# A change to a kernel

A Trainium2 kernel in Tile for eight cores. Each change is traced through the code before it is run; then its result is given, and at the end why.

## The inputs

From the reference program:

~~~python
kernel_name = 'mk_flamingo_gated_d2_seqx_r4_b24d50'
~~~

The reference program's inputs, by name, type and shape, before any split over the cores:

~~~text
x: bfloat16 [8, 112, 1024]
ctx_4096: bfloat16 [8, 375, 1024]
g_xattn: bfloat16 [2]
g_ffn: bfloat16 [2]
L0_xattn_Wq: bfloat16 [1024, 4096]
L0_xattn_Wk: bfloat16 [1024, 1024]
L0_xattn_Wv: bfloat16 [1024, 1024]
L0_xattn_Wo: bfloat16 [4096, 1024]
L0_xattn_q_norm_w: bfloat16 [128]
L0_xattn_k_norm_w: bfloat16 [128]
L0_ffn_weight: bfloat16 [1024, 1024]
L1_xattn_Wq: bfloat16 [1536, 1024]
L1_xattn_Wk: bfloat16 [384, 1024]
L1_xattn_Wv: bfloat16 [384, 1024]
L1_xattn_Wo: bfloat16 [1024, 1536]
L1_ffn_A: bfloat16 [8, 16, 1024]
L1_ffn_B: bfloat16 [8, 1024, 16]
L1_ffn_Wr: bfloat16 [8, 1024]
L1_ffn_br: bfloat16 [8]
~~~

## The kernel

This version passes the check below.

~~~python
import concourse.bass as bass
from concourse import mybir
from concourse.kernels.custom_comms.operand import get_peer_info
from concourse.libnrt import ArmIdentity
from concourse.masks import make_identity
AF = mybir.ActivationFunctionType
ALU = mybir.AluOpType
AX = mybir.AxisListType
BF = mybir.dt.bfloat16
F32 = mybir.dt.float32
L0 = 16
X0 = 128
NQ = 112
NC_ = 375
NKV = NQ + NC_
D = 1024
G0 = 8
HD1 = 96
def input_shard_spec():
    b = ("core_a", "core_b", "hbm")
    return {"x": (b, None, None), "ctx_4096": (b, None, None)}
def _bcast_rows(ap, parts, n, offset=0):
    return bass.AP(tensor=ap.tensor, offset=ap.offset + offset, ap=[[0, parts], [1, n]])
def kernel(tc, ins, outs):
    nc = tc.nc
    x = ins["x"][0]
    ctx = ins["ctx_4096"][0]
    out = outs[0]
    v, s, t, gp, sp = nc.vector, nc.scalar, nc.tensor, nc.gpsimd, nc.sync
    with tc.sbuf_pool(name="const", bufs=1) as cp, \
         tc.sbuf_pool(name="w", bufs=1) as wp, \
         tc.sbuf_pool(name="act", bufs=1) as ap_, \
         tc.sbuf_pool(name="ring", bufs=2) as rp, \
         tc.psum_pool(name="ps", bufs=1) as pp:
        def psum(tag, bufs, shape=(128, 512), dt=F32, name=None):
            return pp.tile(list(shape), dt, tag=tag, bufs=bufs, name=name or tag)
        sched = tc.manual_schedule(engines={mybir.EngineType.PE, mybir.EngineType.DVE, mybir.EngineType.SP, mybir.EngineType.Pool, mybir.EngineType.Activation})
        sched.__enter__()
        sync_dep = mybir.DependencyInfo(mybir.DependencyClass.Sync, mybir.DependencyReason.DATA)
        wq_hist = []
        def wload(out_, in_, lag=3):
            d = gp.dma_start(out=out_, in_=in_)
            if len(wq_hist) >= lag:
                tc.add_manual_dep(d.ins, wq_hist[-lag].ins.name, sync_dep, reason="bound the queued weight traffic")
            wq_hist.append(d)
        RB = 12
        def wtile(shape, name, dt=BF):
            return wp.tile(shape, dt, tag="w0", bufs=RB, name=name)
        xT = ap_.tile([128, 8, NQ], BF, name="xT")
        hT = ap_.tile([128, 8, 512], BF, name="hT")
        xtail = ap_.tile([128, 8, 16], BF, name="xtail")
        sp.dma_start_transpose(out=hT[:, :, 128:496], in_=ctx[0:368, :])
        sp.dma_start_transpose(out=xT[:], in_=x[:, :])
        sp.dma_start_transpose(out=xtail[:], in_=ctx[359:375, :])
        g4 = cp.tile([128, 4], BF, name="g4")
        s.dma_start(out=g4[:, 0:2], in_=_bcast_rows(ins["g_xattn"][:], 128, 2))
        s.dma_start(out=g4[:, 2:4], in_=_bcast_rows(ins["g_ffn"][:], 128, 2))
        qkw = cp.tile([128, 2], BF, name="qkw")
        brb = cp.tile([NQ, 8], BF, name="brb")
        wr = cp.tile([8, D], BF, name="wr")
        wk_src = ins["L0_xattn_Wk"].rearrange("(k p) n -> p k n", p=128)
        wk0 = []
        for c in range(2):
            w_ = wtile([128, 8, 512], "wk0")
            for e in range(2):
                wload(w_[:, :, 256 * e:256 * e + 256], wk_src[:, :, 512 * c + 256 * e:512 * c + 256 * e + 256], lag=8)
            wk0.append(w_)
            if c == 0:
                gp.dma_start(out=qkw[:, 0:1], in_=ins["L0_xattn_q_norm_w"][:].rearrange("(p o) -> p o", o=1))
                gp.dma_start(out=qkw[:, 1:2], in_=ins["L0_xattn_k_norm_w"][:].rearrange("(p o) -> p o", o=1))
        wq_src = ins["L0_xattn_Wq"].rearrange("(k p) n -> p k n", p=128)
        wo_src = ins["L0_xattn_Wo"].rearrange("(c p) n -> p c n", p=128)
        wqs, wos = {}, {}
        def load_wq(g):
            wq = wqs[g] = wtile([128, 8, 512], "wq")
            for e in range(2):
                wload(wq[:, :, 256 * e:256 * e + 256], wq_src[:, :, 512 * g + 256 * e:512 * g + 256 * e + 256])
        def load_wo(g):
            wo = wos[g] = wtile([128, 4, D], "wo")
            for e in range(2):
                wload(wo[:, 2 * e:2 * e + 2, :], wo_src[:, 4 * g + 2 * e:4 * g + 2 * e + 2, :])
        ident = cp.tile([128, 128], BF, name="ident")
        make_identity(nc, ident[:])
        load_wq(0)
        wv0 = []
        wv_src = ins["L0_xattn_Wv"].rearrange("(k p) n -> p k n", p=128)
        for c in range(2):
            w_ = wtile([128, 8, 512], "wv0")
            for e in range(2):
                wload(w_[:, :, 256 * e:256 * e + 256], wv_src[:, :, 512 * c + 256 * e:512 * c + 256 * e + 256])
            wv0.append(w_)
            if c == 0:
                load_wq(1)
                load_wo(0)
        ones_mean = cp.tile([128, 128], BF, name="ones_mean")
        v.memset(ones_mean[:], 1.0 / D)
        ones = cp.tile([128, 128], BF, name="ones")
        v.memset(ones[:], 1.0)
        eps = cp.tile([128, 3], F32, name="eps")
        v.memset(eps[:, 0:1], 1e-5)
        v.memset(eps[:, 1:2], 1e-6)
        v.memset(eps[:, 2:3], 128.0 * 1e-6)
        tg = cp.tile([128, 4], F32, name="tg")
        s.activation(out=tg[:], in_=g4[:], func=AF.Tanh)
        s.preload_act_table_set("natural_log_exp_and_others")
        tg16 = cp.tile([128, 1], F32, name="tg16")
        wqk = cp.tile([128, 1], F32, name="wqk")
        identf = cp.tile([128, 128], F32, name="identf")
        P = [cp.tile([NQ, 4, 512], BF, name=f"P{i}") for i in range(3)]
        for p_ in P:
            v.memset(p_[:, :, 0:L0], 0.0)
            v.memset(p_[:, :, L0 + NKV:512], 0.0)
        v.memset(hT[:, :, 0:L0], 0.0)
        h1 = ap_.tile([128, 8, 128], BF, name="h1")
        v.memset(h1[:, :, 0:L0], 0.0)
        class LayerNorm:
            def mean(self, src, tag):
                mp = psum(tag, 1, name="mp")
                for k in range(8):
                    t.matmul(mp[:, 0:NQ], ones_mean[:], src[:, k, :], start=k == 0, stop=k == 7)
                self.xc = rp.tile([128, 8, NQ], BF, tag="xc", bufs=1, name="xc")
                v.tensor_tensor(out=self.xc[:], in0=src[:], in1=mp[:, 0:NQ].unsqueeze(1).broadcast_to([128, 8, NQ]), op=ALU.subtract)
                self.sq = rp.tile([128, 8, NQ], BF, tag="sq", bufs=1, name="sq")
                s.activation(out=self.sq[:], in_=self.xc[:], func=AF.Square)
            def var(self, tag):
                vp = psum(tag, 1, name="vp")
                for k in range(8):
                    t.matmul(vp[:, 0:NQ], ones_mean[:], self.sq[:, k, :], start=k == 0, stop=k == 7)
                lnv = rp.tile([128, NQ], F32, tag="lnv", bufs=1, name="lnv")
                s.activation(out=lnv[:], in_=vp[:, 0:NQ], func=AF.Ln, bias=eps[:, 0:1])
                self.rstd = rp.tile([128, NQ], F32, tag="rstd", bufs=1, name="rstd")
                s.activation(out=self.rstd[:], in_=lnv[:], func=AF.Exp, scale=-0.5)
            def normed(self, dst):
                v.tensor_tensor(out=dst, in0=self.xc[:], in1=self.rstd[:].unsqueeze(1).broadcast_to([128, 8, NQ]), op=ALU.mult)
        filler = []
        def fill(ns):
            while filler and ns > 0:
                cost, fn = filler.pop(0)
                fn()
                ns -= cost
        KT = ap_.tile([128, 8, 512], BF, tag="kvA", name="KT")
        V0 = ap_.tile([128, 4, D], BF, tag="kvB", name="V0")
        kps, ksqs = {}, {}
        def k_ctx(h):
            kp = kps[h] = psum("sc", 3, name="kp") if h % 5 < 3 else psum("o", 2, name="kp")
            for k in range(8):
                t.matmul(kp[:, NQ:NKV], wk0[h // 4][:, k, 128 * (h % 4):128 * (h % 4) + 128], hT[:, k, X0:L0 + NKV], start=k == 0, stop=k == 7)
        def k_lat(h):
            kp = kps[h]
            for k in range(8):
                t.matmul(kp[:, 0:NQ], wk0[h // 4][:, k, 128 * (h % 4):128 * (h % 4) + 128], hT[:, k, L0:X0], start=k == 0, stop=k == 7)
            ksq = ksqs[h] = rp.tile([128, NKV], BF, tag="ksq", name="ksq")
            s.activation(out=ksq[:], in_=kp[:, 0:NKV], func=AF.Square)
        def k_norm(h):
            kp = kps[h]
            ss = psum(("av", "fl")[h % 2], 1, name="ss")
            t.matmul(ss[:, 0:NKV], ones[:], ksqs[h][:], start=True, stop=True)
            rk = rp.tile([128, NKV], F32, tag="rk", name="rk")
            s.activation(out=rk[:], in_=ss[:, 0:NKV], func=AF.Ln, scale=1.0 / 128.0, bias=eps[:, 1:2])
            s.activation(out=rk[:], in_=rk[:], func=AF.Exp, scale=-0.5)
            v.scalar_tensor_tensor(out=KT[:, h, 0:NKV], in0=kp[:, 0:NKV], scalar=wqk[:], in1=rk[:], op0=ALU.mult, op1=ALU.mult)
        def queue_proj(cost, mm, evac, tag="fl", bufs=1):
            box = []
            def step(k):
                if k == 0:
                    box.append(psum(tag, bufs, name="flp"))
                mm(box[0], k)
                if k == 7:
                    evac(box[0])
            for k in range(8):
                filler.append((cost, lambda k=k: step(k)))
        tok = lambda j: slice(128 * j, min(128 * j + 128, L0 + NKV))
        rows_of = lambda j: min(128, L0 + NKV - 128 * j)
        def q_v0(j, c, tag, bufs):
            rows = rows_of(j)
            def mm(p_, k):
                t.matmul(p_[0:rows, :], hT[:, k, tok(j)], wv0[c][:, k, :], start=k == 0, stop=k == 7)
            def evac(p_):
                if c == 0:
                    v.tensor_copy(out=V0[0:rows, j, 0:512], in_=p_[0:rows, :])
                else:
                    s.copy(out=V0[0:rows, j, 512:1024], in_=p_[0:rows, :])
            queue_proj(263, mm, evac, tag, bufs)
        QTs, rqs, PTs = {}, {}, {}
        qps, qsqs, smx, ATs = {}, {}, {}, {}
        def q_proj(g, half):
            wq = wqs[g]
            if half == 0:
                qps[g] = psum("q", 1, name="qp")
            qp = qps[g]
            for h in (2 * half, 2 * half + 1):
                for k in range(8):
                    t.matmul(qp[:, NQ * h:NQ * h + NQ], wq[:, k, 128 * h:128 * h + 128], hT[:, k, L0:X0], start=k == 0, stop=k == 7)
            if half == 1:
                qsq = qsqs[g] = rp.tile([128, 4 * NQ], BF, tag="qsq", name="qsq")
                s.activation(out=qsq[:], in_=qp[:, 0:4 * NQ], func=AF.Square)
                QT = QTs[g] = rp.tile([128, 4 * NQ], BF, tag="QT", name="QT")
                v.tensor_copy(out=QT[:], in_=qp[:, 0:4 * NQ])
        def q_norm(g):
            qsq = qsqs[g]
            qn = psum("av", 1, name="qn")
            for h in range(4):
                t.matmul(qn[0:NQ, h:h + 1], qsq[:, NQ * h:NQ * h + NQ], ones[:, 0:1], start=True, stop=True)
            lnq = rp.tile([NQ, 4], F32, tag="lnq", name="lnq")
            s.activation(out=lnq[:], in_=qn[0:NQ, 0:4], func=AF.Ln, bias=eps[0:NQ, 2:3])
            rq = rqs[g] = rp.tile([NQ, 4], F32, tag="rq", name="rq")
            s.activation(out=rq[:], in_=lnq[:], func=AF.Exp, scale=-0.5)
        def sm_tiles(key):
            smx[key] = [rp.tile([NQ, 4], F32, tag=n, name=n) for n in ("mx", "nb", "sm", "ri")]
        keys = slice(L0, L0 + NKV)
        def score0(g, h):
            if h == 0:
                sm_tiles(g)
            mx, nb, sm, ri = smx[g]
            Pt, sca = P[g % 3], rqs[g][:, h:h + 1]
            sc = psum("sc", 3, name="sc")
            t.matmul(sc[0:NQ, 0:NKV], QTs[g][:, NQ * h:NQ * h + NQ], KT[:, g, 0:NKV], start=True, stop=True)
            v.tensor_reduce(out=mx[:, h:h + 1], in_=sc[0:NQ, 0:NKV], op=ALU.max, axis=AX.X)
            v.tensor_scalar(out=nb[:, h:h + 1], in0=mx[:, h:h + 1], scalar1=sca, scalar2=-1.0, op0=ALU.mult, op1=ALU.mult)
            s.activation(out=Pt[:, h, keys], in_=sc[0:NQ, 0:NKV], func=AF.Exp, bias=nb[:, h:h + 1], scale=sca, accum_out=sm[:, h:h + 1])
        def norm0(g, h):
            _, _, sm, ri = smx[g]
            Pt = P[g % 3]
            v.reciprocal(out=ri[:, h:h + 1], in_=sm[:, h:h + 1])
            v.tensor_scalar(out=Pt[:, h, keys], in0=Pt[:, h, keys], scalar1=ri[:, h:h + 1], scalar2=None, op0=ALU.mult)
            if h == 3:
                PT = PTs[g] = rp.tile([128, 16, NQ], BF, tag="PT", bufs=2, name="PT")
                sp.dma_start_transpose(out=PT[:], in_=Pt[:].rearrange("p h c -> p (h c)"))
        def attend(g):
            PTv = PTs[g][:].rearrange("p (h j) q -> p j h q", j=4)
            av = psum("av", 1, name="av")
            for j in range(4):
                rows = rows_of(j)
                t.matmul(av[:, 0:4 * NQ].rearrange("p (h q) -> p h q", h=4), V0[0:rows, j, 128 * g:128 * g + 128], PTv[0:rows, j], start=j == 0, stop=j == 3)
            AT = ATs[g] = rp.tile([128, 4 * NQ], BF, tag="AT", name="AT")
            s.copy(out=AT[:], in_=av[:, 0:4 * NQ])
        def o_mm(g, h, n):
            o_ = (oA, oB)[n // 4]
            t.matmul(o_[:, NQ * (n % 4):NQ * (n % 4) + NQ], wos[g][:, h, 128 * n:128 * n + 128], ATs[g][:, NQ * h:NQ * h + NQ],
                     start=(g == 0 and h == 0 and n % 4 == 0), stop=(g == G0 - 1 and h == 3), skip_group_check=True)
        def o_proj(g, half):
            for h in (2 * half, 2 * half + 1):
                for n in range(8):
                    o_mm(g, h, n)
        LAG = 2
        wk1 = wp.tile([128, 8, 384], BF, name="wk1")
        wv1 = wp.tile([128, 8, 384], BF, name="wv1")
        load_wo(1)
        for g in range(2, G0):
            load_wq(g)
            load_wo(g)
        wf = []
        wf_src = ins["L0_ffn_weight"].rearrange("(k p) n -> p k n", p=128)
        for c in range(2):
            w_ = wtile([128, 8, 512], "wf")
            for e in range(2):
                wload(w_[:, :, 256 * e:256 * e + 256], wf_src[:, :, 512 * c + 256 * e:512 * c + 256 * e + 256])
            wf.append(w_)
        gp.dma_start(out=brb[:], in_=_bcast_rows(ins["L1_ffn_br"][:], NQ, 8))
        gp.dma_start(out=wr[:], in_=ins["L1_ffn_Wr"][:, :])
        KT1 = ap_.tile([HD1, 4, NKV], BF, name="KT1")
        V1 = ap_.tile([128, 4, 384], BF, name="V1")
        def q_k1(h, tag="fl", bufs=1):
            def mm(p_, k):
                t.matmul(p_[0:HD1, 0:NC_], wk1[:, k, HD1 * h:HD1 * h + HD1], hT[:, k, X0:L0 + NKV], start=k == 0, stop=k == 7)
            def evac(p_):
                s.copy(out=KT1[:, h, NQ:NKV], in_=p_[0:HD1, 0:NC_])
            queue_proj(193, mm, evac, tag, bufs)
        def q_v1(j, tag="fl", bufs=1):
            rows = rows_of(j)
            def mm(p_, k):
                t.matmul(p_[0:rows, 0:384], hT[:, k, tok(j)], wv1[:, k, :], start=k == 0, stop=k == 7)
            def evac(p_):
                s.copy(out=V1[0:rows, j, :], in_=p_[0:rows, 0:384])
            queue_proj(198, mm, evac, tag, bufs)
        for j in range(4):
            q_v0(j, 0, *(("fl", 1) if j == 2 else ("o", 2)))
        for j in range(4):
            q_v0(j, 1, "fl", 1)
        ln0 = LayerNorm()
        ln0_mean = ln0.mean
        v.tensor_copy(out=hT[:, :, 496:503], in_=xtail[:, :, 9:16])
        k_ctx(0)
        ln0.mean(xT, "q")
        k_ctx(1)
        ln0.var("q")
        ln0.normed(hT[:, :, L0:X0])
        v.tensor_tensor(out=wqk[:], in0=qkw[:, 0:1], in1=qkw[:, 1:2], op=ALU.mult)
        v.tensor_scalar(out=tg16[:], in0=tg[:, 3:4], scalar1=16.0, scalar2=None, op0=ALU.mult)
        for h in range(8):
            if h < 6:
                k_ctx(h + 2)
            k_lat(h)
            if h > 0:
                k_norm(h - 1)
        v.tensor_copy(out=identf[:], in_=ident[:])
        q_proj(0, 0)
        k_norm(7)
        q_proj(0, 1)
        fill(1050)
        q_norm(0)
        fill(1050)
        budget = {0: (1050, 2100), 1: (2100, 1050), 2: (1050, 1050), 3: (1050, 1050), 4: (1050, 1050), 5: (1050, 1050), 6: (772, 772), 7: (772, 772)}
        for g in range(G0):
            if g == 6:
                q_k1(0)
                q_k1(1)
                q_k1(2, "sc", 3)
                q_k1(3, "sc", 3)
                for j in range(1, 4):
                    q_v1(j, "sc", 3)
            score0(g, 0)
            score0(g, 1)
            norm0(g, 0)
            fill(budget[g][0])
            if g < G0 - 1:
                q_proj(g + 1, 0)
            if g >= LAG:
                attend(g - LAG)
            score0(g, 2)
            norm0(g, 1)
            if g < G0 - 1:
                q_proj(g + 1, 1)
            score0(g, 3)
            norm0(g, 2)
            fill(budget[g][1])
            if g == LAG:
                oA = psum("o", 2, name="oA")
                oB = psum("o", 2, name="oB")
            if g >= LAG:
                o_proj(g - LAG, 0)
            if g < G0 - 1:
                q_norm(g + 1)
            norm0(g, 3)
            if g >= LAG:
                o_proj(g - LAG, 1)
            if g == 4:
                sp.dma_start_transpose(out=wk1[:], in_=ins["L1_xattn_Wk"][:, :])
            if g == 5:
                sp.dma_start_transpose(out=wv1[:], in_=ins["L1_xattn_Wv"][:, :])
        attend(G0 - 2)
        fill(8 * 193)
        o_proj(G0 - 2, 0)
        o_proj(G0 - 2, 1)
        attend(G0 - 1)
        fill(8 * 193)
        for p in range(2):
            for h in range(4):
                for n in range(4 * p, 4 * p + 4):
                    o_mm(G0 - 1, h, n)
        wa = wp.tile([128, 8, 144], BF, name="wa")
        sp.dma_start_transpose(out=wa[:, :, 0:128], in_=ins["L1_ffn_A"].rearrange("h r d -> (h r) d"))
        wq1 = []
        for c in range(4):
            w_ = wtile([128, 8, 384], "wq1")
            sp.dma_start_transpose(out=w_[:], in_=ins["L1_xattn_Wq"][384 * c:384 * c + 384, :])
            wq1.append(w_)
        wo1 = []
        for c in range(3):
            w_ = wtile([128, 4, D], "wo1")
            sp.dma_start_transpose(out=w_[:], in_=ins["L1_xattn_Wo"][:, 512 * c:512 * c + 512])
            wo1.append(w_)
        bl = wp.tile([128, 8, 8, 16], BF, name="bl")
        for c in range(8):
            gp.dma_start(out=bl[:, c], in_=ins["L1_ffn_B"][:, 128 * c:128 * c + 128, :].rearrange("h o r -> o h r"))
        x1b = ap_.tile([128, 8, NQ], BF, name="x1b")
        x1f = ap_.tile([128, 8, NQ], F32, name="x1f")
        x2b = ap_.tile([128, 8, NQ], BF, name="x2b")
        x2f = ap_.tile([128, 8, NQ], F32, name="x2f")
        halves = lambda a, b: [(p_[:, 0:4 * NQ].rearrange("p (n q) -> p n q", n=4), slice(4 * i, 4 * i + 4)) for i, p_ in enumerate((a, b))]
        for pv, sl in halves(oA, oB):
            v.scalar_tensor_tensor(out=x1b[:, sl, :], in0=pv, scalar=tg[:, 0:1], in1=xT[:, sl, :], op0=ALU.mult, op1=ALU.add)
        fill(700)
        l1 = LayerNorm()
        l1.mean(x1b, "q")
        for pv, sl in halves(oA, oB):
            v.scalar_tensor_tensor(out=x1f[:, sl, :], in0=pv, scalar=tg[:, 0:1], in1=xT[:, sl, :], op0=ALU.mult, op1=ALU.add)
        fill(1400)
        wrp = psum("av", 1, shape=(128, 8, 8), dt=BF, name="wrp")
        for k in range(8):
            t.transpose(wrp[:, k, :], wr[:, 128 * k:128 * k + 128], ident[0:8, 0:8])
        v.tensor_copy(out=wa[:, :, 128:136], in_=wrp[:])
        fA = psum("o", 2, name="fA")
        fB = psum("o", 2, name="fB")
        def ffn0(n):
            f_ = (fA, fB)[n // 4]
            for k in range(8):
                t.matmul(f_[:, NQ * (n % 4):NQ * (n % 4) + NQ], wf[n // 4][:, k, 128 * (n % 4):128 * (n % 4) + 128], l1.xc[:, k, :], start=k == 0, stop=k == 7)
        ffn0(0)
        ffn0(1)
        ffn0(2)
        l1.var("q")
        rs = rp.tile([128, NQ], F32, name="rs")
        v.tensor_scalar(out=rs[:], in0=l1.rstd[:], scalar1=tg[:, 2:3], scalar2=None, op0=ALU.mult)
        csp = psum("av", 1, name="csp")
        for k in range(8):
            t.matmul(csp[:, 0:136], ones_mean[:], wa[:, k, 0:136], start=k == 0, stop=k == 7)
        wac = wp.tile([128, 8, 136], BF, name="wac")
        v.tensor_tensor(out=wac[:], in0=wa[:, :, 0:136], in1=csp[:, 0:136].unsqueeze(1).broadcast_to([128, 8, 136]), op=ALU.subtract)
        for n in range(3, 8):
            ffn0(n)
        for pv, sl in halves(fA, fB):
            v.tensor_tensor(out=x2f[:, sl, :], in0=pv, in1=rs[:].unsqueeze(1).broadcast_to([128, 4, NQ]), op=ALU.mult)
            v.tensor_tensor(out=x2b[:, sl, :], in0=x2f[:, sl, :], in1=x1f[:, sl, :], op=ALU.add)
            gp.tensor_tensor(out=x2f[:, sl, :], in0=x2f[:, sl, :], in1=x1f[:, sl, :], op=ALU.add)
        fill(900)
        l2 = LayerNorm()
        l2.mean(x2b, "q")
        fill(10000)
        q1ps = {}
        def q1_proj(g, hs):
            if hs[0] == 0:
                q1ps[g] = psum(("fl", "q")[g % 2], 1, name="qp1")
            qp = q1ps[g]
            for h in hs:
                for k in range(8):
                    t.matmul(qp[0:HD1, NQ * h:NQ * h + NQ], wq1[g][:, k, HD1 * h:HD1 * h + HD1], l2.xc[:, k, :], start=k == 0, stop=k == 7)
        def q1_scale(g):
            QT = QTs[8 + g] = rp.tile([128, 4 * NQ], BF, tag="QT", name="QT1")
            v.tensor_tensor(out=QT[0:HD1, :].rearrange("p (h q) -> p h q", h=4), in0=q1ps[g][0:HD1, 0:4 * NQ].rearrange("p (h q) -> p h q", h=4),
                            in1=rs1[0:HD1, :].unsqueeze(1).broadcast_to([HD1, 4, NQ]), op=ALU.mult)
        k1ps = {}
        def k1_lat(h):
            kp = k1ps[h] = psum("av", 1, name="kp1l")
            for k in range(8):
                t.matmul(kp[0:HD1, 0:NQ], wk1[:, k, HD1 * h:HD1 * h + HD1], l2.xc[:, k, :], start=k == 0, stop=k == 7)
        def k1_scale(h):
            v.tensor_tensor(out=KT1[:, h, 0:NQ], in0=k1ps[h][0:HD1, 0:NQ], in1=l2.rstd[0:HD1, :], op=ALU.mult)
        def score1(g, h):
            if h == 0:
                sm_tiles(8 + g)
                PTs[8 + g] = rp.tile([128, 16, NQ], BF, tag="PT", bufs=2, name="PT1")
            mx, nb, sm, ri = smx[8 + g]
            Pt = P[g % 3]
            i = 4 * g + h
            sc = psum("sc", 3, name="sc1") if g == 3 or i % 5 < 3 else psum("o", 2, name="sc1")
            t.matmul(sc[0:NQ, 0:NKV], QTs[8 + g][0:HD1, NQ * h:NQ * h + NQ], KT1[:, g, :], start=True, stop=True)
            v.tensor_reduce(out=nb[:, h:h + 1], in_=sc[0:NQ, 0:NKV], op=ALU.max, axis=AX.X, negate=True)
            s.activation(out=Pt[:, h, keys], in_=sc[0:NQ, 0:NKV], func=AF.Exp, bias=nb[:, h:h + 1], accum_out=sm[:, h:h + 1])
            if h % 2 == 1:
                sp.dma_start_transpose(out=PTs[8 + g][:, 4 * h - 4:4 * h + 4, :], in_=Pt[:, h - 1:h + 1, :].rearrange("p h c -> p (h c)"))
        A1 = ap_.tile([128, 12, NQ], BF, name="A1")
        ats, avs = {}, {}
        def attend1(g, hs=(0, 1, 2, 3)):
            PT = PTs[8 + g]
            if hs[0] == 0:
                avs[g] = psum("av", 1, name="av1")
            av = avs[g]
            for h in hs:
                for j in range(4):
                    rows = rows_of(j)
                    t.matmul(av[0:NQ, HD1 * h:HD1 * h + HD1], PT[0:rows, 4 * h + j, :], V1[0:rows, j, HD1 * g:HD1 * g + HD1], start=j == 0, stop=j == 3)
            if hs[-1] == 3:
                ri, sm = smx[8 + g][3], smx[8 + g][2]
                v.reciprocal(out=ri[:], in_=sm[:])
                at = ats[g] = rp.tile([NQ, 384], BF, tag="at", name="at")
                v.tensor_tensor(out=at[:].rearrange("p (h d) -> p h d", h=4), in0=av[0:NQ, 0:384].rearrange("p (h d) -> p h d", h=4),
                                in1=ri[:].unsqueeze(2).broadcast_to([NQ, 4, HD1]), op=ALU.mult)
        def turn1(g):
            tp = psum(("fl", "q")[g % 2], 1, shape=(128, 3, NQ), dt=BF, name="atp")
            for c in range(3):
                t.transpose(tp[:, c, :], ats[g][:, 128 * c:128 * c + 128], ident[0:NQ, 0:NQ])
            s.copy(out=A1[:, 3 * g:3 * g + 3, :], in_=tp[:])
        x2t = wtile([NQ, D], "x2t", F32)
        def rows2(c):
            tp = psum(("fl", "q")[c], 1, name="tp")
            for k in range(4):
                t.transpose(tp[0:NQ, 128 * k:128 * k + 128], x2f[:, 4 * c + k, :], identf[:])
            s.copy(out=x2t[:, 512 * c:512 * c + 512], in_=tp[0:NQ, :])
        rs1 = rp.tile([128, NQ], F32, name="rs1")
        k1_lat(0)
        q1_proj(0, (0, 1))
        l2.var("q")
        v.tensor_scalar(out=rs1[:], in0=l2.rstd[:], scalar1=float(HD1) ** -0.5, scalar2=None, op0=ALU.mult)
        k1_scale(0)
        q1_proj(0, (2, 3))
        q1_scale(0)
        k1_lat(1)
        k1_scale(1)
        q1_proj(1, (0, 1))
        score1(0, 0)
        q1_proj(1, (2,))
        score1(0, 1)
        q1_proj(1, (3,))
        score1(0, 2)
        q1_scale(1)
        k1_lat(2)
        k1_scale(2)
        score1(0, 3)
        q1_proj(2, (0,))
        score1(1, 0)
        q1_proj(2, (1,))
        score1(1, 1)
        l2.normed(h1[:, :, L0:X0])
        q1_proj(2, (2,))
        score1(1, 2)
        q1_proj(2, (3,))
        q1_scale(2)
        k1_lat(3)
        k1_scale(3)
        score1(1, 3)
        q1_proj(3, (0,))
        score1(2, 0)
        q1_proj(3, (1,))
        score1(2, 1)
        q1_proj(3, (2, 3))
        q1_scale(3)
        vp = psum("av", 1, name="vp1l")
        for k in range(8):
            t.matmul(vp[:, 0:384], h1[:, k, :], wv1[:, k, :], start=k == 0, stop=k == 7)
        s.copy(out=V1[:, 0, :], in_=vp[:, 0:384])
        score1(2, 2)
        rows2(0)
        score1(2, 3)
        attend1(0)
        score1(3, 0)
        rows2(1)
        score1(3, 1)
        turn1(0)
        attend1(1)
        score1(3, 2)
        wb = wp.tile([128, D], BF, name="wb")
        wbp = psum("fl", 1, shape=(128, 1024), dt=BF, name="wbp")
        for c in range(8):
            t.transpose(wbp[:, 128 * c:128 * c + 128], bl[:, c].rearrange("p h r -> p (h r)"), ident[:])
        score1(3, 3)
        turn1(1)
        s.copy(out=wb[:], in_=wbp[:])
        ops = [psum("o", 2, name="o1") for _ in range(2)]
        def o1(c, ks):
            for k in ks:
                t.matmul(ops[c][0:NQ, :], A1[:, k, :], wo1[k // 4][:, k % 4, 512 * c:512 * c + 512], start=k == 0, stop=k == 11)
        o1(0, range(3))
        o1(1, range(3))
        attend1(2)
        o1(0, range(3, 6))
        o1(1, range(3, 6))
        turn1(2)
        attend1(3, (0, 1))
        o1(0, range(6, 9))
        attend1(3, (2, 3))
        o1(1, range(6, 9))
        turn1(3)
        for c in range(2):
            o1(c, range(9, 12))
        x3 = wtile([NQ, D], "x3", F32)
        x3b = wtile([NQ, D], "x3b")
        x3T = wtile([128, 8, NQ], "x3T")
        st = rp.tile([NQ, 2, 6], F32, name="st")
        tbs = [psum("sc", 3, shape=(128, 4, NQ), dt=BF, name="tb") for _ in range(2)]
        for c in range(2):
            sl = slice(512 * c, 512 * c + 512)
            v.scalar_tensor_tensor(out=x3[:, sl], in0=ops[c][0:NQ, :], scalar=tg[0:NQ, 1:2], in1=x2t[:, sl], op0=ALU.mult, op1=ALU.add)
            s.copy(out=x3b[:, sl], in_=x3[:, sl])
        for c in range(2):
            v.bn_stats(out=st[:, c, :], in_=x3[:, 512 * c:512 * c + 512])
        for c in range(2):
            for k in range(4):
                t.transpose(tbs[c][:, k, :], x3b[:, 512 * c + 128 * k:512 * c + 128 * k + 128], ident[0:NQ, 0:NQ])
            (s.copy if c == 0 else v.tensor_copy)(out=x3T[:, 4 * c:4 * c + 4, :], in_=tbs[c][:])
        lo = psum("av", 1, name="lo")
        for k in range(8):
            t.matmul(lo[0:NQ, 0:136], x3T[:, k, :], wac[:, k, :], start=k == 0, stop=k == 7)
        mv = rp.tile([NQ, 2], F32, name="mv")
        v.bn_aggr(out=mv[:], in_=st[:])
        l3 = rp.tile([NQ, 1], F32, name="l3")
        s.activation(out=l3[:], in_=mv[:, 1:2], func=AF.Ln, bias=eps[0:NQ, 0:1])
        r3 = rp.tile([NQ, 1], F32, name="r3")
        s.activation(out=r3[:], in_=l3[:], func=AF.Exp, scale=-0.5)
        lg = rp.tile([NQ, 8], F32, name="lg")
        v.scalar_tensor_tensor(out=lg[:], in0=lo[0:NQ, 128:136], scalar=r3[:], in1=brb[:], op0=ALU.mult, op1=ALU.add)
        lm = rp.tile([NQ, 1], F32, name="lm")
        v.tensor_reduce(out=lm[:], in_=lg[:], op=ALU.max, axis=AX.X, negate=True)
        le = rp.tile([NQ, 8], F32, name="le")
        ls = rp.tile([NQ, 1], F32, name="ls")
        s.activation(out=le[:], in_=lg[:], func=AF.Exp, bias=lm[:], accum_out=ls[:])
        lw = rp.tile([NQ, 8, 16], BF, name="lw")
        v.tensor_tensor(out=lw[:], in0=lo[0:NQ, 0:128].rearrange("p (h r) -> p h r", h=8), in1=le[:].unsqueeze(2).broadcast_to([NQ, 8, 16]), op=ALU.mult)
        lt = psum("fl", 1, shape=(128, NQ), dt=BF, name="lt")
        t.transpose(lt[:], lw[:].rearrange("p h r -> p (h r)"), ident[0:NQ, 0:NQ])
        lT = rp.tile([128, NQ], BF, name="lT")
        v.tensor_copy(out=lT[:], in_=lt[:])
        r16 = rp.tile([NQ, 1], F32, name="r16")
        v.tensor_tensor(out=r16[:], in0=r3[:], in1=tg16[0:NQ, :], op=ALU.mult)
        li = rp.tile([NQ, 1], F32, name="li")
        v.reciprocal(out=li[:], in_=ls[:])
        v.tensor_tensor(out=r16[:], in0=r16[:], in1=li[:], op=ALU.mult)
        res = [wtile([NQ, 512], f"res{c}") for c in range(2)]
        every = [ap_.tile([NQ, 8, 512], BF, tag=("kvA", "kvB")[c], name=f"every{c}") for c in range(2)]
        for c in range(2):
            fo = psum("sc", 3, name="fo")
            sl = slice(512 * c, 512 * c + 512)
            t.matmul(fo[0:NQ, :], lT[:], wb[:, sl], start=True, stop=True)
            v.scalar_tensor_tensor(out=res[c][:], in0=fo[0:NQ, :], scalar=r16[:], in1=x3[:, sl], op0=ALU.mult, op1=ALU.add)
        sched.__exit__(None, None, None)
        with tc.collective(replica_groups=[list(range(8))], shared_outs=[e[:] for e in every], sems=2) as cc:
            for arm in tc.SwitchCoreId([mybir.EngineType.Pool, mybir.EngineType.SP, mybir.EngineType.Activation], n=128):
                r = arm.logical % 8
                chip = {a.logical % 8: a.pa for k in range(8) for a in [ArmIdentity(int(arm) // 8 * 8 + k, n=128)]}
                if r == 0:
                    arrivals = sum(get_peer_info(chip[i], arm.pa).peer_dma_mask.bit_count() for i in range(1, 8))
                    cc.wait_entry_barrier(synchronizes=[])
                    for c in range(2):
                        sp.dma_start(out=out[0, :, 512 * c:512 * c + 512], in_=res[c][:])
                    for c in range(2):
                        cc.wait_inc(cc.sems[c], arrivals, acquire=[every[c][:]])
                    for c in range(2):
                        sl = slice(512 * c, 512 * c + 512)
                        for i in (1, 4):
                            n = slice(i, min(i + 4, 8) if i == 4 else 4)
                            (sp, s)[c].dma_start(out=out[n, :, sl].rearrange("r p f -> p r f"), in_=every[c][:, n, :])
                else:
                    peer = get_peer_info(arm.pa, chip[0])
                    for c in range(2):
                        cc.remote_dma(every[c][:, r, :], res[c][:], remote_sem=cc.sems[c], pid=peer.peer_pid,
                                      routing_id=peer.peer_routing_id, dma_engine_mask=peer.peer_dma_mask)
~~~

## The check

Each version is built for the chip and then run in the instruction-level simulator with its race detector on. The run must end, and the outputs must be finite and agree with the reference within bounds. A version can fail by a data race, a semaphore race, a deadlock, NaN or inf, wrong values, a read of memory that it has not written, or a refusal by the build. The simulator fills memory that was never written with NaN and refuses most reads of bytes that still belong to an earlier tile. Tile gives a tile its slot at its first write; tiles of one tag take their slots in the order in which the code first writes them, while other ready work may be reordered; a deadlock over slots is found when the kernel is built. The race detector takes semaphore waits and drains, with what follows from them, as order. Queue order serves between TensorE's matmuls and transposes, except in the row-tile case below; on another engine it does not order a compute instruction's write after an earlier compute instruction's read, whatever the distance. It also counts as data races, when nothing orders them, two engines on one PSUM bank and 32-partition quadrant, reads included; two matmuls from different row tiles of one tiling mode into one bank and quadrant; and two Pool instructions in which different Q7 cores both read or both write the same 16 partitions, the cores being counted from each operand's start partition. A wait on an engine's compute instruction covers its earlier compute instructions. Most reads of SBUF or PSUM bytes last written under another tensor's name are refused, padding included.

## Change 1, to the kernel above

~~~diff
--- before.py
+++ after.py
@@ -48,13 +48,14 @@
             return wp.tile(shape, dt, tag="w0", bufs=RB, name=name)
         xT = ap_.tile([128, 8, NQ], BF, name="xT")
         hT = ap_.tile([128, 8, 512], BF, name="hT")
-        xtail = ap_.tile([128, 8, 16], BF, name="xtail")
-        sp.dma_start_transpose(out=hT[:, :, 128:496], in_=ctx[0:368, :])
-        sp.dma_start_transpose(out=xT[:], in_=x[:, :])
-        sp.dma_start_transpose(out=xtail[:], in_=ctx[359:375, :])
+        xin = ap_.tile([128, 4, D], BF, tag="kvB", name="xin")
+        crows = [128, 128, NC_ - 256]
+        for j in range(3):
+            sp.dma_start(out=xin[0:crows[j], j, :], in_=ctx[128 * j:128 * j + crows[j], :])
+        sp.dma_start(out=xin[0:NQ, 3, :], in_=x[:, :])
+        ident = cp.tile([128, 128], BF, name="ident")
+        make_identity(nc, ident[:])
         g4 = cp.tile([128, 4], BF, name="g4")
-        s.dma_start(out=g4[:, 0:2], in_=_bcast_rows(ins["g_xattn"][:], 128, 2))
-        s.dma_start(out=g4[:, 2:4], in_=_bcast_rows(ins["g_ffn"][:], 128, 2))
         qkw = cp.tile([128, 2], BF, name="qkw")
         brb = cp.tile([NQ, 8], BF, name="brb")
         wr = cp.tile([8, D], BF, name="wr")
@@ -63,9 +64,14 @@
         for c in range(2):
             w_ = wtile([128, 8, 512], "wk0")
             for e in range(2):
-                wload(w_[:, :, 256 * e:256 * e + 256], wk_src[:, :, 512 * c + 256 * e:512 * c + 256 * e + 256], lag=8)
+                if (c, e) == (0, 0):
+                    s.dma_start(out=w_[:, :, 0:256], in_=wk_src[:, :, 0:256])
+                else:
+                    wload(w_[:, :, 256 * e:256 * e + 256], wk_src[:, :, 512 * c + 256 * e:512 * c + 256 * e + 256], lag=8)
             wk0.append(w_)
             if c == 0:
+                s.dma_start(out=g4[:, 0:2], in_=_bcast_rows(ins["g_xattn"][:], 128, 2))
+                s.dma_start(out=g4[:, 2:4], in_=_bcast_rows(ins["g_ffn"][:], 128, 2))
                 gp.dma_start(out=qkw[:, 0:1], in_=ins["L0_xattn_q_norm_w"][:].rearrange("(p o) -> p o", o=1))
                 gp.dma_start(out=qkw[:, 1:2], in_=ins["L0_xattn_k_norm_w"][:].rearrange("(p o) -> p o", o=1))
         wq_src = ins["L0_xattn_Wq"].rearrange("(k p) n -> p k n", p=128)
@@ -79,8 +85,6 @@
             wo = wos[g] = wtile([128, 4, D], "wo")
             for e in range(2):
                 wload(wo[:, 2 * e:2 * e + 2, :], wo_src[:, 4 * g + 2 * e:4 * g + 2 * e + 2, :])
-        ident = cp.tile([128, 128], BF, name="ident")
-        make_identity(nc, ident[:])
         load_wq(0)
         wv0 = []
         wv_src = ins["L0_xattn_Wv"].rearrange("(k p) n -> p k n", p=128)
@@ -101,8 +105,6 @@
         v.memset(eps[:, 1:2], 1e-6)
         v.memset(eps[:, 2:3], 128.0 * 1e-6)
         tg = cp.tile([128, 4], F32, name="tg")
-        s.activation(out=tg[:], in_=g4[:], func=AF.Tanh)
-        s.preload_act_table_set("natural_log_exp_and_others")
         tg16 = cp.tile([128, 1], F32, name="tg16")
         wqk = cp.tile([128, 1], F32, name="wqk")
         identf = cp.tile([128, 128], F32, name="identf")
@@ -277,22 +279,33 @@
             q_v0(j, 0, *(("fl", 1) if j == 2 else ("o", 2)))
         for j in range(4):
             q_v0(j, 1, "fl", 1)
+        def turn_in(j, rows, dst, tag):
+            tp = psum(tag, 1, shape=(128, 8, 128), dt=BF, name="tin")
+            for k in range(8):
+                t.transpose(tp[:, k, 0:rows], xin[0:rows, j, 128 * k:128 * k + 128], ident[0:rows, 0:rows])
+            v.tensor_copy(out=dst[:, 0:4, :], in_=tp[:, 0:4, 0:rows])
+            (s.copy if j < 3 else v.tensor_copy)(out=dst[:, 4:8, :], in_=tp[:, 4:8, 0:rows])
+        for j in range(3):
+            turn_in(j, crows[j], hT[:, :, X0 + 128 * j:X0 + 128 * j + crows[j]], ("av", "fl", "q")[j])
+        s.activation(out=tg[:], in_=g4[:], func=AF.Tanh)
+        s.preload_act_table_set("natural_log_exp_and_others")
         ln0 = LayerNorm()
-        ln0_mean = ln0.mean
-        v.tensor_copy(out=hT[:, :, 496:503], in_=xtail[:, :, 9:16])
         k_ctx(0)
+        turn_in(3, NQ, xT, "av")
+        k_ctx(1)
         ln0.mean(xT, "q")
-        k_ctx(1)
+        k_ctx(2)
+        k_ctx(3)
         ln0.var("q")
         ln0.normed(hT[:, :, L0:X0])
         v.tensor_tensor(out=wqk[:], in0=qkw[:, 0:1], in1=qkw[:, 1:2], op=ALU.mult)
         v.tensor_scalar(out=tg16[:], in0=tg[:, 3:4], scalar1=16.0, scalar2=None, op0=ALU.mult)
         for h in range(8):
-            if h < 6:
-                k_ctx(h + 2)
             k_lat(h)
             if h > 0:
                 k_norm(h - 1)
+            if h < 4:
+                k_ctx(h + 4)
         v.tensor_copy(out=identf[:], in_=ident[:])
         q_proj(0, 0)
         k_norm(7)
@@ -321,9 +334,9 @@
             norm0(g, 1)
             if g < G0 - 1:
                 q_proj(g + 1, 1)
+            fill(budget[g][1])
             score0(g, 3)
             norm0(g, 2)
-            fill(budget[g][1])
             if g == LAG:
                 oA = psum("o", 2, name="oA")
                 oB = psum("o", 2, name="oB")
@@ -437,6 +450,8 @@
             t.matmul(sc[0:NQ, 0:NKV], QTs[8 + g][0:HD1, NQ * h:NQ * h + NQ], KT1[:, g, :], start=True, stop=True)
             v.tensor_reduce(out=nb[:, h:h + 1], in_=sc[0:NQ, 0:NKV], op=ALU.max, axis=AX.X, negate=True)
             s.activation(out=Pt[:, h, keys], in_=sc[0:NQ, 0:NKV], func=AF.Exp, bias=nb[:, h:h + 1], accum_out=sm[:, h:h + 1])
+            if h == 1 and g > 0:
+                v.reciprocal(out=smx[7 + g][3][:], in_=smx[7 + g][2][:])
             if h % 2 == 1:
                 sp.dma_start_transpose(out=PTs[8 + g][:, 4 * h - 4:4 * h + 4, :], in_=Pt[:, h - 1:h + 1, :].rearrange("p h c -> p (h c)"))
         A1 = ap_.tile([128, 12, NQ], BF, name="A1")
@@ -452,7 +467,8 @@
                     t.matmul(av[0:NQ, HD1 * h:HD1 * h + HD1], PT[0:rows, 4 * h + j, :], V1[0:rows, j, HD1 * g:HD1 * g + HD1], start=j == 0, stop=j == 3)
             if hs[-1] == 3:
                 ri, sm = smx[8 + g][3], smx[8 + g][2]
-                v.reciprocal(out=ri[:], in_=sm[:])
+                if g == 3:
+                    v.reciprocal(out=ri[:], in_=sm[:])
                 at = ats[g] = rp.tile([NQ, 384], BF, tag="at", name="at")
                 v.tensor_tensor(out=at[:].rearrange("p (h d) -> p h d", h=4), in0=av[0:NQ, 0:384].rearrange("p (h d) -> p h d", h=4),
                                 in1=ri[:].unsqueeze(2).broadcast_to([NQ, 4, HD1]), op=ALU.mult)
@@ -550,14 +566,15 @@
         tbs = [psum("sc", 3, shape=(128, 4, NQ), dt=BF, name="tb") for _ in range(2)]
         for c in range(2):
             sl = slice(512 * c, 512 * c + 512)
-            v.scalar_tensor_tensor(out=x3[:, sl], in0=ops[c][0:NQ, :], scalar=tg[0:NQ, 1:2], in1=x2t[:, sl], op0=ALU.mult, op1=ALU.add)
-            s.copy(out=x3b[:, sl], in_=x3[:, sl])
-        for c in range(2):
-            v.bn_stats(out=st[:, c, :], in_=x3[:, 512 * c:512 * c + 512])
+            v.scalar_tensor_tensor(out=x3b[:, sl], in0=ops[c][0:NQ, :], scalar=tg[0:NQ, 1:2], in1=x2t[:, sl], op0=ALU.mult, op1=ALU.add)
+            s.activation(out=x3[:, sl], in_=ops[c][0:NQ, :], func=AF.Copy, scale=tg[0:NQ, 1:2])
+            gp.tensor_tensor(out=x3[:, sl], in0=x3[:, sl], in1=x2t[:, sl], op=ALU.add)
+        v.bn_stats(out=st[:, 0, :], in_=x3b[:, 0:512])
         for c in range(2):
             for k in range(4):
                 t.transpose(tbs[c][:, k, :], x3b[:, 512 * c + 128 * k:512 * c + 128 * k + 128], ident[0:NQ, 0:NQ])
             (s.copy if c == 0 else v.tensor_copy)(out=x3T[:, 4 * c:4 * c + 4, :], in_=tbs[c][:])
+        v.bn_stats(out=st[:, 1, :], in_=x3b[:, 512:1024])
         lo = psum("av", 1, name="lo")
         for k in range(8):
             t.matmul(lo[0:NQ, 0:136], x3T[:, k, :], wac[:, k, :], start=k == 0, stop=k == 7)
~~~

### Trace

1. The hunks in order:
 - Input loads: three SP DMA transposes and `xtail` give way to plain DMAs into `xin` [128,4,1024] BF (tag "kvB"). `ident` moves earlier.
 - `wk0[0]` columns 0:256 go to the ACT queue without `wload`. The `g4` loads follow.
 - Tanh and the table preload move later.
 - `turn_in` does PE transposes through PSUM tags av, fl, q, av. The `k_ctx` schedule becomes four ahead.
 - In the g loop `fill(budget[g][1])` precedes `score0(g, 3)`.
 - Layer 1 reciprocals for g 0..2 move into `score1`.
 - `x3b` comes directly from PSUM. `x3` is an ACT Copy plus a Pool add. `bn_stats` reads `x3b`.

2. Does `xin` sharing "kvB" block or corrupt `V0`? `xin` takes 4·1024·2 = 8192 bytes, `V0` the same, and `every1` 8·512·2 = 8192, so no space is added. The first writes come in the order `xin`, `V0`, `every1`. `V0` is first written in a `q_v0` evacuation, at the 8th filler item, in `fill(1050)` after `q_proj(0, 1)`. By then PE has issued all four `turn_in` calls, the only readers of `xin`. The slot wait therefore points backwards. `attend` reads `V0[0:rows, j, ...]` with rows 128,128,128,119, exactly the rows that `evac` wrote. No `xin` bytes are read as `V0`.

3. Is every transposed byte written? `crows` = 128,128,119; `xin[0:119, 2]` and `xin[0:112, 3]` are loaded, and `turn_in` reads `xin[0:rows, j, ...]` with `ident[0:rows, 0:rows]`. The destinations in `hT` are 128:256, 256:384 and 384:503, which is X0 to L0+NKV = 503. Columns 0:16 are memset and 16:128 come from `ln0.normed`. `xT` takes all 112 columns. Nothing reads `hT` beyond 503, since `tok(3)` is 384:503.

4. Does the odd count of 119 harm a bf16 transpose? The Trainium skill's PSUM page says that such transposes write two slots as one word, and that an odd count zeroes the half-word after the last element. Here that is `tp[:, k, 119]`; each k starts at 128k, an even slot, so elements 0..118 land at their own addresses. The copies read `0:rows`, never column 119. The page records this as running on the chip. Whether the builder objects to an odd count is not shown; values are right.

5. The `tin` tile is 8·128·2 = 2048 bytes, one bank. DVE reads `tp[:, 0:4]` and ACT reads `tp[:, 4:8]` in the same bank for j<3. Can they collide? Both are accesses to one tile by two engines, and Tile serialises any same-bank pair of two engines within a tensor. Closed by that bank tracking. Slots: av is reused by `turn_in(3)` after `turn_in(0)` evacuates, and q by `ln0.mean` after `turn_in(2)`. Each evacuation waits only on earlier PE work and, for j<3, ACT's copy also on DVE's copy from the same bank.

6. Can the manual queue orders deadlock at the start?
 - PE runs turns 0,1,2, `k_ctx(0)`, turn 3, `k_ctx(1)`, mean, `k_ctx(2)`, `k_ctx(3)`, var.
 - ACT runs its DMAs, copies j=0..2, Tanh, preload, then Square.
 - DVE runs the memsets, copies, then the subtract.
 
 All arrows go forward. `ident` is written by its helper, now issued ahead of the weight DMAs, before the first transpose. Tanh reads `g4` after both its loads, and `tg` is first read later, at `tg16`.

7. PSUM for `kp`: heads 0,1,2,5,6,7 use "sc" (3), heads 3,4 use "o" (2). Before the loop 0..3 are open. At h=0 `k_ctx(4)` takes the second "o". At h=1 `k_norm(0)` precedes `k_ctx(5)`, freeing slot 0; h=2 frees head 1 for head 6; h=3 frees head 2 for head 7. `k_norm` uses av and fl, already evacuated. No cycle. `k_lat`'s start clears the bits of the bank, but its `k_ctx` group is complete, so data stay.

8. `wk0[0]` is written in halves by ACT and Pool queues into disjoint columns, and each `k_ctx` on it waits for the half that it reads. `wq_hist` is one shorter: it holds 3 entries before `load_wq(0)`, so `wq_hist[-3]` exists. Dependencies still point to earlier DMAs.

9. Filler move. Items cost 263; 1050 pops 4 and 2100 pops 8. Counts are 8 before the loop, then 12,20 (g=0), 28,32 (g=1), 40 (g=2), 48, 56, 64 (g=5). All c=0 groups end at 32, so "o" is free for `oA`, `oB` at g=2, and `attend(0)` has its `V0`. `attend(4)` at g=6 has c=1. At g=6 and 7 the fills pop 4 each of the "fl" groups of `q_k1(0)` and `q_k1(1)`; no "sc" group is half-open across `score0(g, 3)`. The order survives.

10. Reciprocals: at `score1(g, 1)` the code uses `smx[7+g]`. g=1 follows `score1(0, 3)`, g=2 follows `score1(1, 3)`, g=3 follows `score1(2, 3)`: all four columns are written. The ri ring has 2 slots. The ri of g=2 is first written at `score1(3, 1)`, needing the ri of g=0, whose last reader `attend1(0)` stands before `score1(3, 0)`. The ri of g=3 needs `attend1(1)`, also earlier. Sm slots free sooner than before. `attend1(3, (2, 3))` still computes its own.

11. Tail. DVE writes `x3b` from `ops[c]` and ACT reads the same bank: again one tile, serialised. `scale=tg[0:NQ, 1:2]` is a per-partition fp32 SBUF pointer, which the Trainium skill's ScalarE page allows as scale. By the Trainium skill's page on ScalarE activation tables Copy ids get special operand handling; a multiply through ScalarE is an ordinary use, and no printed line forbids it. The Pool add has SBUF operands only, all starting at partition 0, so cores agree. Final `res` reads `x3` after the add through a tracked dependency.

12. Ring "w0": x2t is tile 30, then `x3b` 31, `x3` 32, `x3T` 33, res 34 and 35. With 12 slots the last needs 23 freed; wk0, wq, wv0, wo and wf give 22, and the wq1 tiles are finished too. Swapping `x3b` and `x3` changes nothing.

13. Values: `x3` is tg·o1 + x2t in fp32, the same sum as before. Variance from bf16 `x3b` averages rounding over 1024 elements and moves r3 little. Both halves of `st` are written before `bn_aggr`.

14. No fault was found. The riskiest new access is the 119-wide transpose into `tp[:, k, 0:rows]`, closed by the even slot 128k and the `0:rows` reads; next the ACT Copy with a pointer scale. The slot orders of "kvB", ri and "sc" all point backwards. The forecast is a pass, the remaining doubt lying with builder checks on those operands.

Verdict before the run: it passes the check (chance of passing: 80 in 100).

### Result

The version passed the check.

## Why change 1 passed

A near version deadlocked:

~~~text
concourse.bass_interp.DeadlockException: Deadlock detected!
Tile kp_359 (needed by I-360, InstMatmult from kernel.py::149) is waiting for a slot of tag 'sc' of pool 'ps' (bufs=3); all of that tag's slots are held by kp_264, kp_284, kp_306.
Tile wq_195 (needed by I-196, InstDMACopy from kernel.py::42) is waiting for a slot of tag 'w0' of pool 'w' (bufs=12); all of that tag's slots are held by wk0_127, wk0_134, wo_146, wo_180, wo_186, wo_192, wq_137, wq_143, wq_183, wq_189, wv0_140, wv0_149.
If the tiles on a line above must be live at the same time, raise bufs= for their tag or give some of them another tag.
[cut]
~~~

From that version to this one:

~~~diff
--- before.py
+++ after.py
@@ -281,9 +281,9 @@
             q_v0(j, 1, "fl", 1)
         def turn_in(j, rows, dst, tag):
-            tp = psum(tag, 1, shape=(128, 8, rows), dt=BF, name="tin")
+            tp = psum(tag, 1, shape=(128, 8, 128), dt=BF, name="tin")
             for k in range(8):
-                t.transpose(tp[:, k, :], xin[0:rows, j, 128 * k:128 * k + 128], ident[0:rows, 0:rows])
-            v.tensor_copy(out=dst[:, 0:4, :], in_=tp[:, 0:4, :])
-            (s.copy if j < 3 else v.tensor_copy)(out=dst[:, 4:8, :], in_=tp[:, 4:8, :])
+                t.transpose(tp[:, k, 0:rows], xin[0:rows, j, 128 * k:128 * k + 128], ident[0:rows, 0:rows])
+            v.tensor_copy(out=dst[:, 0:4, :], in_=tp[:, 0:4, 0:rows])
+            (s.copy if j < 3 else v.tensor_copy)(out=dst[:, 4:8, :], in_=tp[:, 4:8, 0:rows])
         for j in range(3):
             turn_in(j, crows[j], hT[:, :, X0 + 128 * j:X0 + 128 * j + crows[j]], ("av", "fl", "q")[j])
@@ -302,9 +302,9 @@
         v.tensor_scalar(out=tg16[:], in0=tg[:, 3:4], scalar1=16.0, scalar2=None, op0=ALU.mult)
         for h in range(8):
-            if h < 4:
-                k_ctx(h + 4)
             k_lat(h)
             if h > 0:
                 k_norm(h - 1)
+            if h < 4:
+                k_ctx(h + 4)
         v.tensor_copy(out=identf[:], in_=ident[:])
         q_proj(0, 0)
~~~

The place most easily broken is the "sc" ring (3 slots) under the four-ahead `k_ctx`. Heads with `h % 5 < 3`, so 0, 1, 2, 5, 6, 7, use "sc"; heads 3 and 4 use "o". Before the loop heads 0 to 2 fill "sc". In this version h=1 issues `k_lat(1)`, `k_norm(0)`, then `k_ctx(5)`. `k_norm(0)` contains the last reader of head 0's `kp`, so the slot wait points to earlier work. Heads 6 and 7 follow `k_norm(1)` and `k_norm(2)` likewise.

In the near version `k_ctx(h + 4)` led the body. At h=1 `k_ctx(5)` needed a fourth "sc" slot, and `k_norm(0)`, whose ones-matmul is on PE, stood behind it in the same manual order. The message fits: `kp_359` waits while `kp_264`, `kp_284`, `kp_306` hold all three; counting tiles and instructions in code order, they are heads 5 and 0, 1, 2, and I-360 is the first matmul of `k_ctx(5)`. The `wq_195` wait is likely a consequence. The deciding rule, a slot is free only after its holder's last access, comes from the code's ring and the message.

The near version also packed `tp` at `rows`; 119k is odd for odd k, and by the Trainium skill's PSUM page paired 2-byte transpose writes would then land elsewhere. Not run: the build stopped. Here `tp[:, k, 0:rows]` starts at 128k.

The trace in hindsight. The forecast was right. Step 7 decided it: `k_norm(0)` precedes `k_ctx(5)`, then heads 1 and 2 free slots for 6 and 7. Step 4 closed the other difference, the even start 128k.

Step 2 is false in "at the 8th filler item, in `fill(1050)` after `q_proj(0, 1)`": that fill pops 4 items of 263, so the 8th falls in the next `fill(1050)`, after `q_norm(0)`. The conclusion on `xin` stands, since that is later still.

The result settles step 4's doubt whether the builder objects to an odd transpose count. It settles nothing about the chip.

To carry over. When a change issues projections further ahead under a manual schedule, count the tiles of each PSUM tag held at each trip, and check that the last reader of the slot wanted is issued before the matmul that needs it.
